# A change to a kernel

A Trainium2 kernel in Tile for eight cores. Each change is traced through the code before it is run; then its result is given, and at the end why.

## The inputs

From the reference program:

~~~python
kernel_name = 'mk_seq_preln_d2_jaxref_r8_4c7b14'
~~~

The reference program's inputs, by name, type and shape, before any split over the cores:

~~~text
L0_attn_z: bfloat16 [4, 1024, 128]
L0_attn_W_qkv: bfloat16 [384, 128]
L0_ffn_w_gate: bfloat16 [352, 128]
L0_ffn_w_up: bfloat16 [352, 128]
L0_ffn_w_down: bfloat16 [128, 352]
L1_attn_w_qkv: bfloat16 [384, 128]
L1_attn_w_out: bfloat16 [128, 128]
L1_attn_b_out: bfloat16 [128]
L1_ffn_router_w: bfloat16 [128, 8]
L1_ffn_w1: bfloat16 [8, 128, 512]
L1_ffn_w2: bfloat16 [8, 512, 128]
L1_ffn_bias: bfloat16 [1, 1, 128]
~~~

## The kernel

This version passes the check below.

~~~python
import ml_dtypes
import numpy as np
import concourse.bass as bass
import concourse.tile as tile
from concourse import mybir
F32 = mybir.dt.float32
BF = mybir.dt.bfloat16
I32 = mybir.dt.int32
U32 = mybir.dt.uint32
AF = mybir.ActivationFunctionType
OP = mybir.AluOpType
AX = mybir.AxisListType
NPBF = ml_dtypes.bfloat16
SCALE = float(1.0 / np.sqrt(np.float32(8.0)))
EPS = 1e-5
SAFE = 75.0
GROUPS = [list(range(8))]
def input_shard_spec():
    return {"L0_attn_z": (("core_a", "core_b"), None, None)}
def _consts():
    ident = np.eye(128, dtype=np.float32)
    padp = np.zeros((128, 4, 144), np.float32)
    for j in range(4):
        for g in range(4):
            for d in range(8):
                padp[32 * j + d, g, 32 * j + 8 * g + d] = 1.0
            padp[32 * j + 8, g, 128 + 4 * j + g] = 1.0
    e8 = np.zeros((128, 32), np.float32)
    e8[:, 8] = 1.0
    blk = np.zeros((128, 16), np.float32)
    for r in range(128):
        blk[r, r // 8] = 1.0
    gmask = np.zeros((128, 8), np.float32)
    jmask = np.zeros((128, 2), np.float32)
    for r in range(128):
        gmask[r, (r // 8) % 8] = 1.0
        jmask[r, (r // 32) % 2] = 1.0
    ones = np.zeros((128, 1), np.float32)
    ones[8::32] = 1.0
    io8 = np.tile(np.arange(8, dtype=np.float32)[None], (128, 1))
    big = np.concatenate([padp.reshape(128, 576), e8, blk], axis=1).astype(NPBF)
    small = np.concatenate([np.ones((128, 1)), gmask, jmask, ones, io8], axis=1).astype(np.float32)
    return ident.astype(NPBF), big, small
def _rot_tables():
    i = np.arange(4, dtype=np.float32)
    theta = (np.float32(10000.0) ** (np.float32(-2.0) * (i - np.float32(1.0)) / np.float32(8))).astype(np.float32)
    m = np.arange(1024, dtype=np.float32)
    ang = (m[:, None] * theta).astype(np.float32)
    c = np.cos(ang).astype(np.float32)
    s = np.sin(ang).astype(np.float32)
    rows = (np.arange(128) % 8) // 2
    cf = c[:, rows].T
    sf = s[:, rows].T
    out = np.zeros((2, 128, 2, 2, 512), np.float32)
    for par in range(2):
        for r in range(2):
            pr = par if r == 0 else 1 - par
            out[par, :, r, 0] = cf[:, pr::2]
            out[par, :, r, 1] = sf[:, pr::2]
    return out.astype(NPBF)
def _masks():
    k = np.arange(128)[:, None]
    q = np.arange(128)[None]
    big = np.float32(3.3e38)
    out = np.zeros((2, 128, 2, 128), np.float32)
    for par in range(2):
        out[par, :, 0] = np.where(k <= q, big, 0)
        out[par, :, 1] = np.where(k < q, big, 0) if par == 0 else np.where(k <= q, big, 0)
    return out.astype(NPBF)
def _rank_mats():
    k = np.arange(128)[:, None]
    q = np.arange(128)[None]
    strict = (k < q).astype(np.float32)
    incl = (k <= q).astype(np.float32)
    one = np.ones((128, 128), np.float32)
    out = np.zeros((8, 128, 3, 8, 128), np.float32)
    for c in range(8):
        for r in range(8):
            if r // 2 < c // 2:
                out[c, :, 0, r] = one
            if r // 2 == c // 2:
                out[c, :, 1, r] = one
                if r == c:
                    out[c, :, 2, r] = strict
                else:
                    out[c, :, 2, r] = strict if c % 2 == 0 else incl
    return out.astype(NPBF)
def kernel(tc: tile.TileContext, ins: dict, outs: list) -> None:
    nc = tc.nc
    PE, DVE, ACT, POOL, SP = nc.tensor, nc.vector, nc.scalar, nc.gpsimd, nc.sync
    out = outs[0]
    ident_np, big_np, small_np = _consts()
    ident_d = nc.inline_tensor(ident_np, name="c_ident")
    big_d = nc.inline_tensor(big_np, name="c_big")
    small_d = nc.inline_tensor(small_np, name="c_small")
    rot_d = nc.inline_tensor(_rot_tables(), name="c_rot")
    msk_d = nc.inline_tensor(_masks(), name="c_msk")
    rank_d = nc.inline_tensor(_rank_mats(), name="c_rank")
    from contextlib import ExitStack
    with ExitStack() as es:
        cp = es.enter_context(tc.tile_pool(name="cp", bufs=1))
        wk = es.enter_context(tc.tile_pool(name="wk", bufs=2))
        ep = es.enter_context(tc.tile_pool(name="ep", bufs=6))
        pp = es.enter_context(tc.tile_pool(name="pp", bufs=1, space=bass.MemoryType.PSUM))
        def ps_sc(name):
            return pp.tile([128, 2, 512], F32, tag="sc", bufs=3, name=name)
        def ps_av(name):
            return pp.tile([128, 512], F32, tag="av", bufs=1, name=name)
        def ps_ms(name):
            return pp.tile([128, 512], F32, tag="ms", bufs=1, name=name)
        ACT.preload_act_table_set("exp_and_others")
        z = ins["L0_attn_z"]
        x_all = cp.tile([128, 2, 4, 128], BF, name="x_all")
        zv = z[0].rearrange("(n p r) d -> r p n d", p=128, r=2)
        ident = cp.tile([128, 128], BF, name="ident")
        big = cp.tile([128, big_np.shape[1]], BF, name="big")
        small = cp.tile([128, small_np.shape[1]], F32, name="small")
        w0 = cp.tile([128, 3, 128], BF, name="w0")
        for h in range(2):
            for r in range(2):
                SP.dma_start(out=x_all[:, r, 2 * h : 2 * h + 2], in_=zv[r][:, 2 * h : 2 * h + 2])
        ACT.dma_start(out=ident[:], in_=ident_d[:, :])
        ACT.dma_start(out=w0[:], in_=ins["L0_attn_W_qkv"].rearrange("(c p) d -> p c d", p=128))
        SP.dma_start(out=small[:], in_=small_d[:, :])
        ACT.dma_start(out=big[:], in_=big_d[:, :])
        ident = ident[:]
        padp = big[:, 0:576].rearrange("p (g c) -> p g c", g=4)
        e8 = big[:, 576:608]
        blk16 = big[:, 608:624]
        allone = small[:, 0:1]
        gmask = small[:, 1:9]
        jmask = small[:, 9:11]
        onescol = small[:, 11:12]
        io8 = small[:, 12:20]
        pid_pe = PE.partition_id()
        par_pe = pid_pe % 2
        partner = (pid_pe + 1 - par_pe * 2).with_bounds(min_val=0, max_val=7)
        pid_sp = SP.partition_id()
        par_sp = pid_sp % 2
        wq_p = cp.tile([128, 4, 128], BF, name="wq_p")
        wk_p = cp.tile([128, 4, 128], BF, name="wk_p")
        mhalf = cp.tile([128, 4], F32, name="mhalf")
        e_t = cp.tile([128, 16], F32, name="e_t")
        vp0 = cp.tile([128, 2, 4, 16, 32], BF, name="vp0")
        negm = cp.tile([128, 4, 512], BF, name="negm")
        def ln_stats(blocks):
            nb = len(blocks)
            st = wk.tile([128, nb, 6], F32, tag=f"st{nb}", name="st")
            mv = wk.tile([128, nb, 2], F32, tag=f"mv{nb}", name="mv")
            rs = wk.tile([128, 2, nb], F32, tag=f"rs{nb}", name="rs")
            for i, b in enumerate(blocks):
                DVE.bn_stats(out=st[:, i, :], in_=b)
            for i in range(nb):
                DVE.bn_aggr(out=mv[:, i, :], in_=st[:, i, :])
            POOL.tensor_scalar(out=rs[:, 0, :], in0=mv[:, :, 1], scalar1=EPS, scalar2=None, op0=OP.add)
            POOL.tensor_tensor(out=rs[:, 1, :], in0=rs[:, 0, :], in1=mhalf[:, 0:nb], op=OP.pow)
            return mv, rs
        def ln_apply(o, x, mv, rs, i):
            DVE.tensor_scalar(
                out=o, in0=x, scalar1=mv[:, i, 0:1], scalar2=rs[:, 1, i : i + 1], op0=OP.subtract, op1=OP.mult
            )
        def fp4(x, o, cols, tag):
            nbk = cols // 16
            am = wk.tile([128, 2, nbk], F32, tag=tag + "am", name="am")
            s, inv = am[:, 0, :], am[:, 1, :]
            xb = x.rearrange("p (b k) -> p b k", k=16)
            DVE.tensor_reduce(out=s, in_=xb, axis=AX.X, op=OP.max, apply_absolute_value=True)
            DVE.tensor_scalar(out=s, in0=s, scalar1=1.0 / 6.0, scalar2=1e-12, op0=OP.mult, op1=OP.max)
            DVE.reciprocal(out=inv, in_=s)
            DVE.tensor_scalar(out=inv, in0=inv, scalar1=1.0 - 2.0**-22, scalar2=None, op0=OP.mult)
            v = wk.tile([128, cols], F32, tag=tag + "v", name="fv")
            m = wk.tile([128, cols], F32, tag=tag + "m", name="fm")
            vb = v[:].rearrange("p (b k) -> p b k", k=16)
            DVE.tensor_tensor(out=vb, in0=xb, in1=inv.unsqueeze(2).to_broadcast([128, nbk, 16]), op=OP.mult)
            DVE.tensor_scalar(
                out=m[:].bitcast(I32), in0=v[:].bitcast(I32), scalar1=0x7F800000, scalar2=None, op0=OP.bitwise_and
            )
            DVE.tensor_scalar(out=m[:], in0=m[:], scalar1=1.0, scalar2=1.5 * 2.0**22, op0=OP.max, op1=OP.mult)
            DVE.tensor_tensor(out=v[:], in0=v[:], in1=m[:], op=OP.add)
            DVE.tensor_tensor(out=v[:], in0=v[:], in1=m[:], op=OP.subtract)
            DVE.tensor_tensor(
                out=o.rearrange("p (b k) -> p b k", k=16),
                in0=vb,
                in1=s.unsqueeze(2).to_broadcast([128, nbk, 16]),
                op=OP.mult,
            )
        z0 = cp.tile([128, 2, 4, 128], BF, name="z0")
        zT = cp.tile([128, 2, 512], BF, name="zT")
        k0 = [cp.tile([128, 2, 512], BF, tag=f"k_{g}", name=f"k0_{g}") for g in range(4)]
        q0 = [cp.tile([128, 2, 512], BF, tag=f"q_{g}", name=f"q0_{g}") for g in range(4)]
        wq_c = cp.tile([128, 128], BF, name="wq_c")
        wk_c = cp.tile([128, 128], BF, name="wk_c")
        wv_c = cp.tile([128, 128], BF, name="wv_c")
        def fill_w0():
            w0t = ps_ms("w0t")
            for c in range(3):
                PE.matmul(w0t[:, c * 128 : (c + 1) * 128], lhsT=w0[:, c, :], rhs=ident, start=True, stop=True)
            wc_v = w0t[:, 0:384].rearrange("p (h w d) -> p w h d", w=3, d=8)
            wp_v = w0t[:, 0:384].rearrange("p (j g w d) -> p w g j d", j=4, g=4, w=3)
            h8 = lambda t: t[:].rearrange("p (h d) -> p h d", d=8)
            p8 = lambda t: t[:].rearrange("p g (j r) -> p g j r", j=4)[:, :, :, 0:8]
            for g in range(4):
                ACT.copy(out=p8(wk_p)[:, g], in_=wp_v[:, 1, g])
                ACT.copy(out=p8(wq_p)[:, g], in_=wp_v[:, 0, g])
            ACT.copy(out=h8(wv_c), in_=wc_v[:, 2])
            ACT.copy(out=h8(wq_c), in_=wc_v[:, 0])
            ACT.copy(out=h8(wk_c), in_=wc_v[:, 1])
        def q_proj(g, lo, hi, shift):
            qp = ps_ms("qp")
            PE.matmul(
                qp[:, lo:hi], lhsT=wq_p[:, g, :], rhs=zT[:, bass.ds(par_pe, 1), lo:hi], start=True, stop=not shift
            )
            if shift:
                PE.matmul(qp[:, lo:hi], lhsT=ident, rhs=negm[:, g, lo:hi], start=False, stop=True)
            for jp in range(2):
                DVE.tensor_scalar(
                    out=q0[g][:, jp, lo:hi], in0=qp[:, lo:hi], scalar1=jmask[:, jp : jp + 1], scalar2=None, op0=OP.mult
                )
        def k_proj(g, h, eng):
            lo, hi = h * 256, (h + 1) * 256
            kp = ps_ms("kp")
            for r in range(2):
                PE.matmul(
                    kp[:, r * 256 : (r + 1) * 256], lhsT=wk_p[:, g, :], rhs=zT[:, r, lo:hi], start=True, stop=True
                )
            kv = kp[:].rearrange("p (r c) -> p r c", r=2)
            if eng is ACT:
                ACT.activation(out=k0[g][:, :, lo:hi], in_=kv, func=AF.Identity, bias=onescol)
            else:
                DVE.tensor_scalar(out=k0[g][:, :, lo:hi], in0=kv, scalar1=onescol, scalar2=None, op0=OP.add)
        def v_proj(h):
            vps = ps_ms("vps")
            for r in range(2):
                for n in range(2):
                    c = r * 256 + n * 128
                    PE.matmul(
                        vps[:, c : c + 128],
                        lhsT=zT[:, r, (2 * h + n) * 128 : (2 * h + n + 1) * 128],
                        rhs=wv_c[:],
                        start=True,
                        stop=True,
                    )
            for r in range(2):
                DVE.tensor_copy(
                    out=vp0[:, r, 2 * h : 2 * h + 2, :, 0:8],
                    in_=vps[:, r * 256 : (r + 1) * 256].rearrange("p (n h d) -> p n h d", n=2, d=8),
                )
        bnd = cp.tile([16, 8], F32, name="bnd")
        flagi = cp.tile([1, 1], I32, name="flagi")
        def score_norms():
            for i in range(3):
                b = ps_ms("bk")
                if i < 2:
                    PE.matmul(b[:], lhsT=wk_c[:], rhs=zT[:, i, :], start=True, stop=True)
                else:
                    PE.matmul(b[:], lhsT=wq_c[:], rhs=zT[:, bass.ds(par_pe, 1), :], start=True, stop=True)
                sq = wk.tile([128, 512], BF, tag="sq", name="sq")
                DVE.tensor_copy(out=sq[:], in_=b[:])
                POOL.tensor_tensor(out=sq[:], in0=sq[:], in1=sq[:], op=OP.mult)
                nk = ps_ms("nk")
                PE.matmul(nk[0:16, :], lhsT=blk16, rhs=sq[:], start=True, stop=True)
                DVE.tensor_reduce(out=bnd[:, i : i + 1], in_=nk[0:16, :], axis=AX.X, op=OP.max)
        def score_flag():
            DVE.tensor_tensor(out=bnd[:, 3:4], in0=bnd[:, 0:1], in1=bnd[:, 1:2], op=OP.max)
            DVE.tensor_tensor(out=bnd[:, 4:5], in0=bnd[:, 3:4], in1=bnd[:, 2:3], op=OP.mult)
            DVE.tensor_scalar(
                out=bnd[:, 5:6], in0=bnd[:, 4:5], scalar1=(SAFE / SCALE) ** 2, scalar2=None, op0=OP.is_gt
            )
            bs = ps_ms("bs")
            PE.matmul(bs[0:1, 0:1], lhsT=bnd[:, 5:6], rhs=allone[0:16, :], start=True, stop=True)
            return DVE.tensor_copy(out=flagi[:], in_=bs[0:1, 0:1])
        def find_max():
            for g in range(4):
                if g > 1:
                    k_proj(g, 0, DVE)
                    k_proj(g, 1, DVE)
                q_proj(g, 0, 512, False)
                mx = wk.tile([128, 4, 128], BF, tag="mx_f", bufs=1, name="mx_f")
                DVE.memset(mx[:], 0.0)
                for n in range(4):
                    for j in range(4):
                        fs = ps_sc("fs")
                        for r in range(2):
                            PE.matmul(
                                fs[:, r, :],
                                lhsT=q0[g][32 * j : 32 * j + 32, j % 2, n * 128 : (n + 1) * 128],
                                rhs=k0[g][32 * j : 32 * j + 32, r, :],
                                start=True,
                                stop=True,
                                tile_position=(32 * j, 0),
                            )
                        DVE.tensor_reduce(
                            out=mx[:, n, 32 * j + 8 : 32 * j + 9], in_=fs[:], axis=AX.XY, op=OP.max, negate=True
                        )
                    ft = ps_ms("ft")
                    PE.matmul(ft[:, 0:128], lhsT=mx[:, n, :], rhs=ident, start=True, stop=True)
                    DVE.tensor_copy(out=negm[:, g, n * 128 : (n + 1) * 128], in_=ft[:, 0:128])
        pend = []
        def flush():
            while pend:
                pend.pop(0)()
        def pair(av, g, kt, qf, vt, n, qlo, qn, first, last, mask, after=None, into=None):
            es = []
            for jp in range(2):
                ps = ps_sc("s")
                psv = ps[:].rearrange("p a (r c) -> p a r c", r=2)
                for r in range(2):
                    for t in range(2):
                        PE.matmul(
                            psv[:, t, r, 0:qn],
                            lhsT=kt[64 * t : 64 * t + 64, r, n * 128 : (n + 1) * 128],
                            rhs=qf(jp)[64 * t : 64 * t + 64, qlo : qlo + qn],
                            start=True,
                            stop=True,
                            tile_position=(64 * t, 0),
                        )
                e = into[jp] if into else ep.tile([128, 2, 2, 256], BF, tag="e", name="e")
                ACT.activation(out=e[:, :, :, 0:qn], in_=psv[:, :, :, 0:qn], func=AF.Exp, scale=SCALE)
                if mask:
                    DVE.tensor_tensor(
                        out=e[:, :, :, 0:128],
                        in0=e[:, :, :, 0:128],
                        in1=msk[:].unsqueeze(1).to_broadcast([128, 2, 2, 128]),
                        op=OP.min,
                    )
                es.append(e)
            flush()
            def weigh():
                alo = qlo % 256
                for r in range(2):
                    for t in range(2):
                        for jp in range(2):
                            j = jp + 2 * t
                            PE.matmul(
                                av[32 * j : 32 * j + 32, alo : alo + qn],
                                lhsT=e8 if vt is None else vt[:, r, n, 4 * j + g, :],
                                rhs=es[jp][:, t, r, 0:qn],
                                start=first and r == 0,
                                stop=last and r == 1,
                                tile_position=(0, 32 * j),
                                skip_group_check=True,
                            )
                if after is not None:
                    after()
            if into is None:
                pend.append(weigh)
            return es
        def finish(av, g, ys, part=None):
            if part is None:
                DVE.tensor_copy(out=ys[:, g, :], in_=av[:, 0:256])
            else:
                DVE.tensor_tensor(out=ys[:, g, :], in0=av[:, 0:256], in1=part, op=OP.add)
        def normalise(ys, out_t):
            ps = ps_ms("op")
            for b in range(2):
                for g in range(4):
                    PE.matmul(
                        ps[:, b * 144 : (b + 1) * 144],
                        lhsT=ys[:, g, b * 128 : (b + 1) * 128],
                        rhs=padp[:, g, :],
                        start=g == 0,
                        stop=g == 3,
                    )
            pv = ps[:, 0:288].rearrange("p (b c) -> p b c", b=2)
            rd = wk.tile([128, 2, 16], F32, tag="rd", name="rd")
            DVE.reciprocal(out=rd[:], in_=pv[:, :, 128:144])
            DVE.tensor_tensor(
                out=out_t[:].rearrange("p b (h d) -> p b h d", d=8),
                in0=pv[:, :, 0:128].rearrange("p b (h d) -> p b h d", d=8),
                in1=rd[:].unsqueeze(3).to_broadcast([128, 2, 16, 8]),
                op=OP.mult,
            )
        def l0_units(s, g, ys):
            avs = []
            def one(n, into=None):
                if n == 0 and not avs:
                    avs.append(ps_av("av"))
                av = avs[0]
                return pair(
                    av, g, k0[g], lambda jp: q0[g][:, jp, :], vp0, n, s * 256, 256, n == 0, n == 3, False,
                    (lambda: finish(av, g, ys)) if n == 3 else None, into,
                )
            return [lambda into=None, n=n: one(n, into) for n in range(4)]
        def run(thunks, hooks=None, last=True):
            for i, t in enumerate(thunks):
                t()
                if hooks and i in hooks:
                    hooks[i]()
            if last:
                flush()
        def transpose2(x, tag):
            ps = ps_ms("tp")
            for b in range(2):
                PE.matmul(ps[:, b * 128 : (b + 1) * 128], lhsT=x[:, b, :], rhs=ident, start=True, stop=True)
            o = wk.tile([128, 256], BF, tag=tag, name="tps")
            DVE.tensor_copy(out=o[:], in_=ps[:, 0:256])
            return o
        hq = [cp.tile([128, 384], BF, name=f"hq{b}") for b in range(2)]
        def prep_weights():
            wqz = cp.tile([128, 1152], BF, name="wqz")
            POOL.memset(wqz[:, 1120:1152], 0.0)
            for lo, hi in ((0, 352), (352, 704), (704, 1056), (1056, 1120)):
                fp4(wall[:, lo:hi], wqz[:, lo:hi], hi - lo, "fh" if hi - lo == 352 else "fl")
            wgu = cp.tile([128, 2, 352], BF, name="wgu")
            for i in range(2):
                ps = ps_ms("wtp")
                for c in range(3):
                    PE.matmul(
                        ps[:, c * 128 : (c + 1) * 128],
                        lhsT=wqz[:, i * 384 + c * 128 : i * 384 + (c + 1) * 128],
                        rhs=ident,
                        start=True,
                        stop=True,
                    )
                DVE.tensor_copy(out=wgu[:, i, :], in_=ps[:, 0:352])
            wdt = cp.tile([128, 3, 128], BF, name="wdt")
            ps = ps_ms("wtp")
            for c in range(3):
                PE.matmul(
                    ps[:, c * 128 : (c + 1) * 128],
                    lhsT=wqz[:, 768 + c * 128 : 896 + c * 128],
                    rhs=ident,
                    start=True,
                    stop=True,
                )
            DVE.tensor_copy(out=wdt[:], in_=ps[:, 0:384].rearrange("p (c d) -> p c d", c=3))
            for b in range(2):
                POOL.memset(hq[b][:, 352:384], 0.0)
            w1t = cp.tile([128, 3, 128], BF, name="w1t")
            w1x = cp.tile([128, 2, 128], BF, name="w1x")
            ps = ps_ms("wtp")
            for c in range(3):
                PE.matmul(ps[:, c * 128 : (c + 1) * 128], lhsT=wl1[:, c, :], rhs=ident, start=True, stop=True)
            DVE.tensor_copy(out=w1t[:], in_=ps[:, 0:384].rearrange("p (c d) -> p c d", c=3))
            pv = ps[:, 0:256].rearrange("p (c h i) -> p c h i", c=2, i=2)
            xv = w1x[:].rearrange("p c (h i) -> p c h i", i=2)
            DVE.tensor_copy(out=xv[:, :, :, 0], in_=pv[:, :, :, 1])
            DVE.tensor_scalar(out=xv[:, :, :, 1], in0=pv[:, :, :, 0], scalar1=-1.0, scalar2=None, op0=OP.mult)
            wot = cp.tile([128, 128], BF, name="wot")
            ps = ps_ms("wtp")
            PE.matmul(ps[:, 0:128], lhsT=wo_n[:], rhs=ident, start=True, stop=True)
            DVE.tensor_copy(out=wot[:], in_=ps[:, 0:128])
            return wgu, wdt, w1t, w1x, wot
        x2 = [cp.tile([128, 2, 128], F32, name=f"x2_{s}") for s in range(2)]
        z3T = [cp.tile([128, 256], BF, name=f"z3T_{s}") for s in range(2)]
        z3e = [cp.tile([128, 8, 256], BF, name=f"z3e_{s}") for s in range(2)]
        kk = cp.tile([128, 2, 512], BF, name="kk")
        kr = cp.tile([128, 2, 512], BF, name="kr")
        qm = [[cp.tile([128, 1024], BF, name=f"qm_0{jp}") for jp in range(2)], None]
        qr = [[cp.tile([128, 1024], BF, name=f"qr_0{jp}") for jp in range(2)], None]
        def ffn(s, yn):
            x1 = cp.tile([128, 2, 128], F32, name=f"x1_{s}")
            normalise(yn, x1)
            DVE.tensor_tensor(out=x1[:], in0=x1[:], in1=x_own[:, 2 * s : 2 * s + 2, :], op=OP.add)
            mv, rs = ln_stats([x1[:, b, :] for b in range(2)])
            zf = wk.tile([128, 2, 128], F32, tag="zf", bufs=1, name="zf")
            for b in range(2):
                ln_apply(zf[:, b, :], x1[:, b, :], mv, rs, b)
            xq = wk.tile([128, 2, 128], BF, tag="xq", bufs=1, name="xq")
            fp4(zf[:].rearrange("p b c -> p (b c)"), xq[:].rearrange("p b c -> p (b c)"), 256, "fx")
            xqT = transpose2(xq, "xqT")
            yield
            hT = wk.tile([128, 2, 3, 128], BF, tag="hT", bufs=1, name="hT")
            gus = []
            for b in range(2):
                gu = ps_sc("gu")
                for i in range(2):
                    PE.matmul(
                        gu[:, i, 0:352],
                        lhsT=xqT[:, b * 128 : (b + 1) * 128],
                        rhs=wgu[:, i, :],
                        start=True,
                        stop=True,
                    )
                ex = wk.tile([128, 352], F32, tag="ex", name="ex")
                ACT.activation(out=ex[:], in_=gu[:, 0, 0:352], func=AF.Tanh, scale=0.5)
                gus.append((gu, ex))
            for b in range(2):
                gu, ex = gus[b]
                h = wk.tile([128, 352], F32, tag="h", name="h")
                DVE.scalar_tensor_tensor(
                    out=ex[:], in0=ex[:], scalar=1.0, in1=gu[:, 0, 0:352], op0=OP.add, op1=OP.mult
                )
                DVE.scalar_tensor_tensor(
                    out=h[:], in0=ex[:], scalar=0.5, in1=gu[:, 1, 0:352], op0=OP.mult, op1=OP.mult
                )
                gus[b] = h
            for b in range(2):
                fp4(gus[b][:], hq[b][:, 0:352], 352, "fh")
                tp = ps_ms("htp")
                for c in range(3):
                    PE.matmul(
                        tp[:, c * 128 : (c + 1) * 128],
                        lhsT=hq[b][:, c * 128 : (c + 1) * 128],
                        rhs=ident,
                        start=True,
                        stop=True,
                    )
                DVE.tensor_copy(out=hT[:, b], in_=tp[:, 0:384].rearrange("p (c d) -> p c d", c=3))
            dp = ps_ms("dp")
            for b in range(2):
                for c in range(3):
                    PE.matmul(
                        dp[:, b * 128 : (b + 1) * 128],
                        lhsT=hT[:, b, c, :],
                        rhs=wdt[:, c, :],
                        start=c == 0,
                        stop=c == 2,
                    )
            DVE.tensor_tensor(
                out=x2[s][:], in0=dp[:, 0:256].rearrange("p (b c) -> p b c", b=2), in1=x1[:], op=OP.add
            )
            mv, rs = ln_stats([x2[s][:, b, :] for b in range(2)])
            z3 = wk.tile([128, 2, 128], BF, tag="z3", bufs=1, name="z3")
            for b in range(2):
                ln_apply(z3[:, b, :], x2[s][:, b, :], mv, rs, b)
            tp = ps_ms("z3tp")
            for b in range(2):
                PE.matmul(tp[:, b * 128 : (b + 1) * 128], lhsT=z3[:, b, :], rhs=ident, start=True, stop=True)
            DVE.tensor_copy(out=z3T[s][:], in_=tp[:, 0:256])
            with tc.collective(replica_groups=GROUPS, shared_outs=[z3e[s][:]], sems=1) as cc:
                (recv,) = cc.sems
                inc = cc.remote_dma_broadcast_einops(
                    z3e[s][:], z3T[s][:], remote_sem=recv, repeat="R p f -> S p R f"
                )
                cc.wait_inc(recv, inc, acquire=[z3e[s][:]])
        qsrc = [[None, None], [None, None]]
        def l1_proj(s, r):
            src = z3T[s][:] if r == 0 else z3e[s][:, bass.ds(partner, 1), :]
            cs = slice(s * 256, (s + 1) * 256)
            lo = 0 if r == 0 else 1
            C = rot[:, r, 0, cs]
            S = rot[:, r, 1, cs]
            a = ps_ms("pa")
            for c in range(lo, 2):
                PE.matmul(a[:, c * 256 : (c + 1) * 256], lhsT=w1t[:, c, :], rhs=src, start=True, stop=True)
            DVE.tensor_copy(out=kk[:, r, cs], in_=a[:, 256:512])
            if r == 0:
                qa = wk.tile([128, 256], BF, tag="qa", name="qa")
                qb = wk.tile([128, 256], BF, tag="qb", name="qb")
                DVE.tensor_copy(out=qa[:], in_=a[:, 0:256])
            b = ps_ms("pb")
            for c in range(lo, 2):
                PE.matmul(b[:, c * 256 : (c + 1) * 256], lhsT=w1x[:, c, :], rhs=src, start=True, stop=True)
            t1 = wk.tile([128, 2, 256], BF, tag="rt1", name="rt1")
            t2 = wk.tile([128, 2, 256], BF, tag="rt2", name="rt2")
            DVE.tensor_tensor(
                out=t2[:, lo:2, :],
                in0=b[:].rearrange("p (c t) -> p c t", c=2)[:, lo:2, :],
                in1=S.unsqueeze(1).to_broadcast([128, 2 - lo, 256]),
                op=OP.mult,
            )
            DVE.tensor_tensor(out=t1[:, 1, :], in0=kk[:, r, cs], in1=C, op=OP.mult)
            DVE.tensor_tensor(out=kr[:, r, cs], in0=t1[:, 1, :], in1=t2[:, 1, :], op=OP.add)
            if r == 0:
                DVE.tensor_tensor(out=t1[:, 0, :], in0=qa[:], in1=C, op=OP.mult)
                DVE.tensor_tensor(out=qb[:], in0=t1[:, 0, :], in1=t2[:, 0, :], op=OP.add)
                qsrc[s] = [qa, qb]
            v = ps_ms("pv")
            if r == 0:
                for n in range(2):
                    PE.matmul(
                        v[:, n * 128 : (n + 1) * 128],
                        lhsT=z3T[s][:, n * 128 : (n + 1) * 128],
                        rhs=w1t[:, 2, :],
                        start=True,
                        stop=True,
                    )
            else:
                for n in range(2):
                    PE.matmul(
                        v[:, n * 128 : (n + 1) * 128],
                        lhsT=z3e[s][:, bass.ds(partner, 1), n * 128 : (n + 1) * 128],
                        rhs=w1t[:, 2, :],
                        start=True,
                        stop=True,
                    )
            DVE.tensor_copy(
                out=vp1[:, r, 2 * s : 2 * s + 2, :, 0:8],
                in_=v[:, 0:256].rearrange("p (n h d) -> p n h d", n=2, d=8),
            )
        def l1_masks(s, g, eng):
            for dst, x in zip((qm[s], qr[s]), qsrc[s]):
                for jp in range(2):
                    i = 4 * jp + g
                    eng.tensor_scalar(
                        out=dst[jp][:, g * 256 : (g + 1) * 256],
                        in0=x[:],
                        scalar1=gmask[:, i : i + 1],
                        scalar2=None,
                        op0=OP.mult,
                    )
        def l1_units(s, g, num_ns, den_ns, after):
            todo = [("den", n) for n in den_ns] + [("num", n) for n in num_ns]
            avs = []
            def one(i):
                if i == 0:
                    avs.append(ps_av("av"))
                av = avs[0]
                kind, n = todo[i]
                first, last = i == 0, i == len(todo) - 1
                den = kind == "den"
                lo = 0 if den else max(n * 128 - s * 256, 0)
                qt = qm[s] if den else qr[s]
                pair(
                    av, g, kk if den else kr,
                    lambda jp: qt[jp][:, g * 256 : (g + 1) * 256],
                    None if den else vp1, n, lo, 256 - lo, first, last, not den and n >= 2 * s,
                    (lambda: after(av, g)) if last else None,
                )
            return [lambda i=i: one(i) for i in range(len(todo))]
        fin = [cp.tile([128, 2, 128], BF, name=f"fin_{s}") for s in range(2)]
        fall = [cp.tile([128, 8, 2, 128], BF, name=f"fall_{s}") for s in range(2)]
        x3b = [cp.tile([128, 2, 128], F32, name=f"x3b_{s}") for s in range(2)]
        z4T = [None, None]
        oh = cp.tile([128, 4, 2, 8], BF, name="oh")
        pk = cp.tile([128, 4, 2], F32, name="pk")
        def post_attn(s, yn):
            yt = wk.tile([128, 2, 128], BF, tag="yt", bufs=1, name="yt")
            normalise(yn, yt)
            yT = transpose2(yt, "yT")
            ops = ps_ms("wo")
            for b in range(2):
                PE.matmul(
                    ops[:, b * 128 : (b + 1) * 128],
                    lhsT=yT[:, b * 128 : (b + 1) * 128],
                    rhs=wot[:],
                    start=True,
                    stop=True,
                )
            ps = ops[:, 0:256].rearrange("p (b c) -> p b c", b=2)
            x3 = cp.tile([128, 2, 128], F32, name=f"x3_{s}")
            DVE.tensor_tensor(
                out=x3[:], in0=x2[s][:], in1=bo[:].unsqueeze(1).to_broadcast([128, 2, 128]), op=OP.add
            )
            DVE.tensor_tensor(out=x3[:], in0=ps, in1=x3[:], op=OP.add)
            DVE.tensor_tensor(
                out=x3b[s][:], in0=x3[:], in1=mb[:].unsqueeze(1).to_broadcast([128, 2, 128]), op=OP.add
            )
            mv, rs = ln_stats([x3[:, b, :] for b in range(2)])
            z4 = wk.tile([128, 2, 128], BF, tag="z4", bufs=1, name="z4")
            for b in range(2):
                ln_apply(z4[:, b, :], x3[:, b, :], mv, rs, b)
            z4T[s] = transpose2(z4, "z4T")
            lp = ps_ms("lp")
            for b in range(2):
                PE.matmul(
                    lp[:, b * 8 : (b + 1) * 8],
                    lhsT=z4T[s][:, b * 128 : (b + 1) * 128],
                    rhs=rw[:],
                    start=True,
                    stop=True,
                )
            lg = wk.tile([128, 2, 8], F32, tag="lg", name="lg")
            DVE.tensor_copy(out=lg[:], in_=lp[:, 0:16].rearrange("p (b e) -> p b e", b=2))
            v8 = wk.tile([128, 2, 8], F32, tag="v8", name="v8")
            ix = wk.tile([128, 2, 8], U32, tag="ix", name="ix")
            for b in range(2):
                DVE.max(out=v8[:, b, :], in_=lg[:, b, :])
                DVE.max_index(out=ix[:, b, :], in_max=v8[:, b, :], in_values=lg[:, b, :])
            ixf = wk.tile([128, 2, 8], F32, tag="ixf", name="ixf")
            DVE.tensor_copy(out=ixf[:], in_=ix[:])
            DVE.tensor_tensor(
                out=oh[:, 2 * s : 2 * s + 2],
                in0=io8.unsqueeze(1).unsqueeze(1).to_broadcast([128, 2, 2, 8]),
                in1=ixf[:, :, 0:2].unsqueeze(3).to_broadcast([128, 2, 2, 8]),
                op=OP.is_equal,
            )
            DVE.tensor_tensor(
                out=d8[:, 2 * s : 2 * s + 2, :],
                in0=v8[:],
                in1=v8[:, :, 0:1].to_broadcast([128, 2, 8]),
                op=OP.subtract,
            )
            POOL.tensor_tensor(
                out=d8[:, 2 * s : 2 * s + 2, :].rearrange("p b e -> p (b e)"),
                in0=e_t[:],
                in1=d8[:, 2 * s : 2 * s + 2, :].rearrange("p b e -> p (b e)"),
                op=OP.pow,
            )
            sm = wk.tile([128, 2], F32, tag="smx", name="smx")
            DVE.tensor_reduce(out=sm[:], in_=d8[:, 2 * s : 2 * s + 2, :], axis=AX.X, op=OP.add)
            DVE.reciprocal(out=sm[:], in_=sm[:])
            DVE.tensor_tensor(
                out=pk[:, 2 * s : 2 * s + 2, :],
                in0=d8[:, 2 * s : 2 * s + 2, 0:2],
                in1=sm[:].unsqueeze(2).to_broadcast([128, 2, 2]),
                op=OP.mult,
            )
        d8 = cp.tile([128, 4, 8], F32, name="d8")
        hTm = [[None] * 8, [None] * 8]
        def moe_up(s):
            for e in range(8):
                ps = ps_sc("mu")
                for c in range(4):
                    PE.matmul(
                        ps[:, c // 2, (c % 2) * 256 : (c % 2) * 256 + 256],
                        lhsT=w1s[:, e, c * 128 : (c + 1) * 128],
                        rhs=z4T[s][:],
                        start=True,
                        stop=True,
                    )
                hT = cp.tile([128, 4, 256], BF, tag=f"k_{e}" if s == 0 and e < 4 else f"hm_{s}_{e}", name=f"hm_{s}_{e}")
                ACT.activation(
                    out=hT[:], in_=ps[:].rearrange("p a (b t) -> p (a b) t", b=2), func=AF.Gelu_apprx_tanh
                )
                hTm[s][e] = hT
        gate = cp.tile([128, 4, 8], F32, name="gate")
        def gating():
            ohg = cp.tile([128, 8, 64], BF, name="ohg")
            ohf = oh[:].rearrange("p n k e -> p (n k e)")
            with tc.collective(replica_groups=GROUPS, shared_outs=[ohg[:]], sems=1) as cc:
                (recv,) = cc.sems
                inc = cc.remote_dma_broadcast_einops(ohg[:], ohf, remote_sem=recv, repeat="R p f -> S p R f")
                cc.wait_inc(recv, inc, acquire=[ohg[:]])
            rk = ps_ms("rk")
            for i in range(3):
                for r in range(8):
                    PE.matmul(
                        rk[:, i * 64 : (i + 1) * 64],
                        lhsT=rkm[:, i, r, :],
                        rhs=ohg[:, r, :],
                        start=r == 0,
                        stop=r == 7,
                    )
            pre = wk.tile([128, 4, 16], F32, tag="pre", bufs=1, name="pre")
            DVE.tensor_reduce(
                out=pre[:, 0, :], in_=rk[:, 0:64].rearrange("p (n c) -> p c n", n=4), axis=AX.X, op=OP.add
            )
            for n in range(3):
                DVE.tensor_tensor(
                    out=pre[:, n + 1, :], in0=pre[:, n, :], in1=rk[:, 64 + n * 16 : 80 + n * 16], op=OP.add
                )
            pf = pre[:].rearrange("p n c -> p (n c)")
            DVE.tensor_tensor(out=pf, in0=pf, in1=rk[:, 128:192], op=OP.add)
            kp_ = wk.tile([128, 4, 2, 8], F32, tag="kept", bufs=1, name="kept")
            DVE.scalar_tensor_tensor(
                out=kp_[:].rearrange("p n k e -> p (n k e)"),
                in0=pf,
                scalar=512.0,
                in1=ohf,
                op0=OP.is_lt,
                op1=OP.mult,
            )
            DVE.tensor_tensor(
                out=kp_[:], in0=kp_[:], in1=pk[:].unsqueeze(3).to_broadcast([128, 4, 2, 8]), op=OP.mult
            )
            DVE.tensor_tensor(out=gate[:], in0=kp_[:, :, 0, :], in1=kp_[:, :, 1, :], op=OP.add)
        def moe_down(s):
            for half in range(2):
                if half:
                    two = ps_sc("md")
                    ps = [two[:, b, :] for b in range(2)]
                else:
                    ps = [ps_ms("md")[:], ps_av("md")[:]]
                for b in range(2):
                    for i in range(4):
                        for c in range(4):
                            PE.matmul(
                                ps[b][:, i * 128 : (i + 1) * 128],
                                lhsT=hTm[s][half * 4 + i][:, c, b * 128 : (b + 1) * 128],
                                rhs=w2s[:, half * 4 + i, c, :],
                                start=c == 0,
                                stop=c == 3,
                            )
                for i in range(4):
                    for b in range(2):
                        e = half * 4 + i
                        DVE.scalar_tensor_tensor(
                            out=fin[s][:, b, :] if e == 7 else x3b[s][:, b, :],
                            in0=ps[b][:, i * 128 : (i + 1) * 128],
                            scalar=gate[:, 2 * s + b, e : e + 1],
                            in1=x3b[s][:, b, :],
                            op0=OP.mult,
                            op1=OP.add,
                        )
            with tc.collective(replica_groups=GROUPS, shared_outs=[fall[s][:]], sems=1) as cc:
                (recv,) = cc.sems
                inc = cc.remote_dma_broadcast_einops(
                    fall[s][:].rearrange("p r b d -> p r (b d)"),
                    fin[s][:].rearrange("p b d -> p (b d)"),
                    remote_sem=recv,
                    repeat="R p f -> S p R f",
                )
                cc.wait_inc(recv, inc, acquire=[fall[s][:]])
            ov = out.rearrange("b (n p r) d -> b p r n d", p=128, r=2)
            for b in range(4):
                (SP if b % 2 else ACT).dma_start(
                    out=ov[b][:, :, 2 * s : 2 * s + 2, :], in_=fall[s][:, 2 * b : 2 * b + 2, :, :]
                )
        def ys_tile():
            return wk.tile([128, 4, 256], BF, tag="yn", name="yn")
        ysw = ys_tile()
        EN = mybir.EngineType
        def vp0_fill(n):
            POOL.memset(vp0[:, :, n], 0.0)
            return POOL.memset(vp0[:, :, n, :, 8:9], 1.0)
        def blocks(h):
            return [(r, n) for r in range(2) for n in (2 * h, 2 * h + 1)]
        def normed(h, lns):
            zt = ps_sc("zt")
            for i, (r, n) in enumerate(blocks(h)):
                ln_apply(z0[:, r, n, :], x_all[:, r, n, :], *lns[h], i)
                PE.matmul(zt[:, r, (n % 2) * 128 : (n % 2 + 1) * 128], lhsT=z0[:, r, n, :], rhs=ident, start=True, stop=True)
            return zt
        with tc.manual_schedule(engines={EN.PE, EN.DVE, EN.Activation, EN.Pool}):
            POOL.memset(mhalf[:], -0.5)
            POOL.memset(wk_p[:], 0.0)
            POOL.memset(wq_p[:], 0.0)
            vp0_fill(0)
            lns = []
            for h in range(2):
                lns.append(ln_stats([x_all[:, r, n, :] for r, n in blocks(h)]))
            for n in range(1, 4):
                vp0_fill(n)
            POOL.memset(e_t[:], float(np.e))
            a_pool = POOL.memset(negm[:], 0.0)
            fill_w0()
            zt = normed(0, lns)
            ACT.copy(out=zT[:, :, 0:256], in_=zt[:, :, 0:256])
            k_proj(0, 0, ACT)
            q_proj(0, 0, 256, False)
            us = l0_units(0, 0, ysw)
            es = [us[0]()]
            zt = normed(1, lns)
            v_proj(0)
            DVE.tensor_copy(out=zT[:, :, 256:512], in_=zt[:, :, 0:256])
            es.append(us[1]())
            k_proj(0, 1, DVE)
            v_proj(1)
            es.append(us[2]())
            k_proj(1, 0, DVE)
            q_proj(1, 0, 256, False)
            score_norms()
            es.append(us[3]())
            k_proj(1, 1, DVE)
            a_dve = score_flag()
            unsafe = nc.values_load(flagi[0:1, 0:1], min_val=0, max_val=16)
            with tc.If(unsafe > 0):
                kept = pend[:]
                pend.clear()
                find_max()
                for g in range(2):
                    q_proj(g, 0, 256, True)
                for n in range(3):
                    us[n]()
                flush()
                us[3](es[3])
                pend[:] = kept
        with tc.issue_after(a_dve.ins), tc.issue_after(a_pool.ins):
            x_own = cp.tile([128, 4, 128], BF, name="x_own")
            SP.dma_start(out=x_own[:], in_=zv[bass.ds(par_sp, 1)].rearrange("r p n d -> p (r n) d"))
            wall = cp.tile([128, 1120], BF, name="wall")
            vp1 = cp.tile([128, 2, 4, 16, 32], BF, name="vp1")
            POOL.memset(wall[96:128, 256:384], 0.0)
            POOL.memset(wall[96:128, 640:768], 0.0)
            POOL.memset(vp1[:], 0.0)
            for i, nm_ in enumerate(("L0_ffn_w_gate", "L0_ffn_w_up")):
                w = ins[nm_]
                SP.dma_start(
                    out=wall[:, i * 384 : i * 384 + 256].rearrange("p (c d) -> p c d", c=2),
                    in_=w[0:256, :].rearrange("(c p) d -> p c d", p=128),
                )
                SP.dma_start(out=wall[0:96, i * 384 + 256 : i * 384 + 384], in_=w[256:352, :])
            SP.dma_start(out=wall[:, 768:1120], in_=ins["L0_ffn_w_down"][:, :])
            wl1 = cp.tile([128, 3, 128], BF, name="wl1")
            SP.dma_start(out=wl1[:], in_=ins["L1_attn_w_qkv"].rearrange("(c p) d -> p c d", p=128))
            wo_n = cp.tile([128, 128], BF, name="wo_n")
            SP.dma_start(out=wo_n[:], in_=ins["L1_attn_w_out"][:, :])
            bo = cp.tile([128, 128], BF, name="bo")
            SP.dma_start(out=bo[:], in_=ins["L1_attn_b_out"][:].partition_broadcast(128))
            mb = cp.tile([128, 128], BF, name="mb")
            SP.dma_start(out=mb[:], in_=ins["L1_ffn_bias"].rearrange("a b d -> (a b d)").partition_broadcast(128))
            rot = cp.tile([128, 2, 2, 512], BF, name="rot")
            SP.dma_start(out=rot[:], in_=rot_d[bass.ds(par_sp, 1)].rearrange("o p r t c -> p (o r) t c"))
            msk = cp.tile([128, 2, 128], BF, name="msk")
            SP.dma_start(out=msk[:], in_=msk_d[bass.ds(par_sp, 1)].rearrange("o p r c -> p (o r) c"))
            rw = cp.tile([128, 8], BF, name="rw")
            SP.dma_start(out=rw[:], in_=ins["L1_ffn_router_w"][:, :])
            w1s = cp.tile([128, 8, 512], BF, name="w1s")
            w2s = cp.tile([128, 8, 4, 128], BF, name="w2s")
            SP.dma_start(out=w1s[:], in_=ins["L1_ffn_w1"].rearrange("e h f -> h e f"))
            SP.dma_start(out=w2s[:], in_=ins["L1_ffn_w2"].rearrange("e (c p) h -> p e c h", p=128))
            rkm = cp.tile([128, 3, 8, 128], BF, name="rkm")
            SP.dma_start(out=rkm[:], in_=rank_d[bass.ds(pid_sp, 1)].rearrange("o p t r c -> p (o t) r c"))
        for g in range(1, 4):
            if g > 1:
                k_proj(g, 0, DVE)
                k_proj(g, 1, DVE)
                q_proj(g, 0, 256, True)
            run(l0_units(0, g, ysw), last=g == 3)
        for g in range(4):
            q_proj(g, 256, 512, True)
        with tc.issue_after(a_dve.ins), tc.issue_after(a_pool.ins):
            wgu, wdt, w1t, w1x, wot = prep_weights()
        f = ffn(0, ysw)
        next(f)
        ysw = ys_tile()
        run([t for g in range(4) for t in l0_units(1, g, ysw)], {4: lambda: next(f, None)})
        l1_proj(0, 0)
        l1_masks(0, 0, DVE)
        for g in range(1, 4):
            l1_masks(0, g, POOL)
        l1_proj(0, 1)
        f = ffn(1, ysw)
        next(f)
        part = cp.tile([128, 4, 256], F32, name="part")
        def save(av, g):
            DVE.tensor_copy(out=part[:, g, :], in_=av[:, 0:256])
        run([t for g in range(4) for t in l1_units(0, g, [0, 1], [0, 1], save)], {5: lambda: next(f, None)})
        qm[1] = [cp.tile([128, 1024], BF, tag=f"q_{jp}", name=f"qm_1{jp}") for jp in range(2)]
        qr[1] = [cp.tile([128, 1024], BF, tag=f"q_{2 + jp}", name=f"qr_1{jp}") for jp in range(2)]
        l1_proj(1, 0)
        l1_proj(1, 1)
        ysw = ys_tile()
        run([t for g in range(4) for t in l1_units(0, g, [], [2, 3], lambda av, g: finish(av, g, ysw, part[:, g, :]))])
        for g in range(4):
            l1_masks(1, g, POOL)
        post_attn(0, ysw)
        ysb = ys_tile()
        run([t for g in range(4) for t in l1_units(1, g, [0, 1, 2, 3], [0, 1, 2, 3], lambda av, g: finish(av, g, ysb))])
        post_attn(1, ysb)
        moe_up(0)
        moe_up(1)
        gating()
        moe_down(0)
        moe_down(1)
~~~

## The check

Each version is built for the chip and then run in the instruction-level simulator with its race detector on. The run must end, and the outputs must be finite and agree with the reference within bounds. A version can fail by a data race, a semaphore race, a deadlock, NaN or inf, wrong values, a read of memory that it has not written, or a refusal by the build. The simulator fills memory that was never written with NaN and refuses most reads of bytes that still belong to an earlier tile. Tile gives a tile its slot at its first write; tiles of one tag take their slots in the order in which the code first writes them, while other ready work may be reordered; a deadlock over slots is found when the kernel is built. The race detector takes semaphore waits and drains, with what follows from them, as order. Queue order serves between TensorE's matmuls and transposes, except in the row-tile case below; on another engine it does not order a compute instruction's write after an earlier compute instruction's read, whatever the distance. It also counts as data races, when nothing orders them, two engines on one PSUM bank and 32-partition quadrant, reads included; two matmuls from different row tiles of one tiling mode into one bank and quadrant; and two Pool instructions in which different Q7 cores both read or both write the same 16 partitions, the cores being counted from each operand's start partition. A wait on an engine's compute instruction covers its earlier compute instructions. Most reads of SBUF or PSUM bytes last written under another tensor's name are refused, padding included.

## Change 1, to the kernel above

~~~diff
--- before.py
+++ after.py
@@ -13,7 +13,7 @@
 NPBF = ml_dtypes.bfloat16
 SCALE = float(1.0 / np.sqrt(np.float32(8.0)))
 EPS = 1e-5
-SAFE = 75.0
+SAFE = 72.0
 GROUPS = [list(range(8))]
 def input_shard_spec():
     return {"L0_attn_z": (("core_a", "core_b"), None, None)}
@@ -205,8 +205,8 @@
             ACT.copy(out=h8(wv_c), in_=wc_v[:, 2])
             ACT.copy(out=h8(wq_c), in_=wc_v[:, 0])
             ACT.copy(out=h8(wk_c), in_=wc_v[:, 1])
-        def q_proj(g, lo, hi, shift):
-            qp = ps_ms("qp")
+        def q_proj(g, lo, hi, shift, alloc=ps_ms):
+            qp = alloc("qp")
             PE.matmul(
                 qp[:, lo:hi], lhsT=wq_p[:, g, :], rhs=zT[:, bass.ds(par_pe, 1), lo:hi], start=True, stop=not shift
             )
@@ -247,19 +247,20 @@
                 )
         bnd = cp.tile([16, 8], F32, name="bnd")
         flagi = cp.tile([1, 1], I32, name="flagi")
-        def score_norms():
-            for i in range(3):
-                b = ps_ms("bk")
-                if i < 2:
-                    PE.matmul(b[:], lhsT=wk_c[:], rhs=zT[:, i, :], start=True, stop=True)
-                else:
-                    PE.matmul(b[:], lhsT=wq_c[:], rhs=zT[:, bass.ds(par_pe, 1), :], start=True, stop=True)
-                sq = wk.tile([128, 512], BF, tag="sq", name="sq")
-                DVE.tensor_copy(out=sq[:], in_=b[:])
-                POOL.tensor_tensor(out=sq[:], in0=sq[:], in1=sq[:], op=OP.mult)
-                nk = ps_ms("nk")
-                PE.matmul(nk[0:16, :], lhsT=blk16, rhs=sq[:], start=True, stop=True)
-                DVE.tensor_reduce(out=bnd[:, i : i + 1], in_=nk[0:16, :], axis=AX.X, op=OP.max)
+        sqs = [None] * 3
+        def score_squares(i):
+            b = ps_ms("bk")
+            if i < 2:
+                PE.matmul(b[:], lhsT=wk_c[:], rhs=zT[:, i, :], start=True, stop=True)
+            else:
+                PE.matmul(b[:], lhsT=wq_c[:], rhs=zT[:, bass.ds(par_pe, 1), :], start=True, stop=True)
+            sqs[i] = wk.tile([128, 512], BF, tag="sq", bufs=3, name="sq")
+            DVE.tensor_copy(out=sqs[i][:], in_=b[:])
+            return POOL.tensor_tensor(out=sqs[i][:], in0=sqs[i][:], in1=sqs[i][:], op=OP.mult)
+        def score_norms(i):
+            nk = ps_ms("nk")
+            PE.matmul(nk[0:16, :], lhsT=blk16, rhs=sqs[i][:], start=True, stop=True)
+            DVE.tensor_reduce(out=bnd[:, i : i + 1], in_=nk[0:16, :], axis=AX.X, op=OP.max)
         def score_flag():
             DVE.tensor_tensor(out=bnd[:, 3:4], in0=bnd[:, 0:1], in1=bnd[:, 1:2], op=OP.max)
             DVE.tensor_tensor(out=bnd[:, 4:5], in0=bnd[:, 3:4], in1=bnd[:, 2:3], op=OP.mult)
@@ -271,9 +272,6 @@
             return DVE.tensor_copy(out=flagi[:], in_=bs[0:1, 0:1])
         def find_max():
             for g in range(4):
-                if g > 1:
-                    k_proj(g, 0, DVE)
-                    k_proj(g, 1, DVE)
                 q_proj(g, 0, 512, False)
                 mx = wk.tile([128, 4, 128], BF, tag="mx_f", bufs=1, name="mx_f")
                 DVE.memset(mx[:], 0.0)
@@ -819,33 +817,49 @@
             zt = normed(0, lns)
             ACT.copy(out=zT[:, :, 0:256], in_=zt[:, :, 0:256])
             k_proj(0, 0, ACT)
-            q_proj(0, 0, 256, False)
-            us = l0_units(0, 0, ysw)
-            es = [us[0]()]
             zt = normed(1, lns)
+            q_proj(0, 0, 256, False, ps_av)
+            us = [l0_units(0, g, ysw) for g in range(4)]
+            us[0][0]()
+            DVE.tensor_copy(out=zT[:, :, 256:512], in_=zt[:, :, 0:256])
+            k_proj(0, 1, DVE)
             v_proj(0)
-            DVE.tensor_copy(out=zT[:, :, 256:512], in_=zt[:, :, 0:256])
-            es.append(us[1]())
-            k_proj(0, 1, DVE)
+            us[0][1]()
             v_proj(1)
-            es.append(us[2]())
             k_proj(1, 0, DVE)
+            us[0][2]()
             q_proj(1, 0, 256, False)
-            score_norms()
-            es.append(us[3]())
             k_proj(1, 1, DVE)
-            a_dve = score_flag()
+            us[0][3]()
+            us[1][0]()
+            for i in range(3):
+                a_pool = score_squares(i)
+                if i == 2:
+                    k_proj(2, 0, DVE)
+                us[1][i + 1]()
+            k_proj(2, 1, DVE)
+            q_proj(2, 0, 256, False)
+            us[2][0]()
+            for i in range(3):
+                score_norms(i)
+                if i == 2:
+                    a_dve = score_flag()
+                    k_proj(3, 0, DVE)
+                    k_proj(3, 1, DVE)
+                    q_proj(3, 0, 256, False)
+                held = us[2][i + 1]()
             unsafe = nc.values_load(flagi[0:1, 0:1], min_val=0, max_val=16)
             with tc.If(unsafe > 0):
                 kept = pend[:]
                 pend.clear()
                 find_max()
-                for g in range(2):
+                for g in range(4):
                     q_proj(g, 0, 256, True)
-                for n in range(3):
-                    us[n]()
+                for g in range(3):
+                    for n in range(4 if g < 2 else 3):
+                        us[g][n]()
                 flush()
-                us[3](es[3])
+                us[2][3](held)
                 pend[:] = kept
         with tc.issue_after(a_dve.ins), tc.issue_after(a_pool.ins):
             x_own = cp.tile([128, 4, 128], BF, name="x_own")
@@ -883,12 +897,7 @@
             SP.dma_start(out=w2s[:], in_=ins["L1_ffn_w2"].rearrange("e (c p) h -> p e c h", p=128))
             rkm = cp.tile([128, 3, 8, 128], BF, name="rkm")
             SP.dma_start(out=rkm[:], in_=rank_d[bass.ds(pid_sp, 1)].rearrange("o p t r c -> p (o t) r c"))
-        for g in range(1, 4):
-            if g > 1:
-                k_proj(g, 0, DVE)
-                k_proj(g, 1, DVE)
-                q_proj(g, 0, 256, True)
-            run(l0_units(0, g, ysw), last=g == 3)
+        run(us[3])
         for g in range(4):
             q_proj(g, 256, 512, True)
         with tc.issue_after(a_dve.ins), tc.issue_after(a_pool.ins):
@@ -896,7 +905,7 @@
         f = ffn(0, ysw)
         next(f)
         ysw = ys_tile()
-        run([t for g in range(4) for t in l0_units(1, g, ysw)], {4: lambda: next(f, None)})
+        run([t for g in range(4) for t in l0_units(1, g, ysw)], {5: lambda: next(f, None)})
         l1_proj(0, 0)
         l1_masks(0, 0, DVE)
         for g in range(1, 4):
~~~

### Trace

1. Hunks, in order.
 - `SAFE` goes from 75.0 to 72.0; it feeds one immediate in `score_flag`.
 - `q_proj` gains `alloc=ps_ms`, so `qp` may come from tag "ms" or "av" (PSUM, one slot each).
 - `score_norms` is split into `score_squares(i)` and `score_norms(i)`; tag "sq" goes to 3 slots, with tiles kept in `sqs`.
 - `find_max` drops `k_proj(g, 0/1)` for g > 1.
 - The scheduled block is rewritten: groups 0, 1 and 2 run before the `tc.If`; `us` becomes a list of four unit lists; the If replays groups 0, 1 and 2; `held` replaces `es[3]`.
 - The loop over g = 1..3 after the loads becomes `run(us[3])`.
 - The hook index of the first `ffn` moves from 4 to 5.

2. `SAFE`. The immediate `(SAFE / SCALE) ** 2` becomes smaller, so the flag trips slightly earlier. The exponent bound only gets tighter. Closed.

3. `q_proj(0, 0, 256, False, ps_av)`. The tile is [128, 512] F32, one bank in either tag. It is written by PE and read by two DVE `tensor_scalar`s. The next "av" tile is the group 0 accumulator, whose first write is in `weigh` of `us[0][0]`, run by the `flush()` in `us[0][1]`. By then both reads of `qp` stand earlier in the code, so its release precedes that write. Closed by the order of those lines.

4. "sc" slots around `zt = normed(1, lns)`. Three slots: zt of h=0, zt of h=1, then the two "s" tiles of `us[0][0]`. The first s takes slot three; the second needs the first zt released, which needs only `ACT.copy(out=zT[:, :, 0:256], ...)`, earlier on ACT. The second zt is read by `DVE.tensor_copy(out=zT[:, :, 256:512], ...)`, which needs nothing from the later scores. Closed.

5. Are the keys and queries written before use? `us[0][0]` and `us[0][1]` read key columns 0..255, from `k_proj(0, 0, ACT)`. `us[0][2]` reads columns 256..383, written by `k_proj(0, 1, DVE)` after zT's second half. `v_proj(0)` precedes the weigh of `us[0][0]`, which runs in `us[0][1]`. `v_proj(1)` precedes `us[0][2]`, and the weigh of n = 2 comes later. Group 1 has both key halves and its query before `us[1][0]`; group 2 has `k_proj(2, 0)` in trip i = 2, then `k_proj(2, 1)` and `q_proj(2, ...)`. Group 3 is filled in trip i = 2 of the second loop, ahead of the If, so `find_max` finds `k0[2]` and `k0[3]` ready. Closed.

6. `score_squares` and `score_norms`. Three "sq" tiles are live between the loops, and the tag has three slots. DVE writes, POOL squares in place in SBUF, PE reads, all under the same tile name. `b` and `nk` pass through "ms" one at a time, each read before the next is written. All three columns of `bnd` are filled before `score_flag()` in i = 2. The growth is 1 KiB per partition. `a_pool` is rebound to the last Pool square, a legal argument of `issue_after`. Closed.

7. The accumulators in tag "av". `ps_av` has `bufs=1`. `l0_units` is unchanged:
 `if n == 0 and not avs:`
 `    avs.append(ps_av("av"))`
 `av = avs[0]`
 Each call of `l0_units` owns one `avs`, so group g gets one tile A_g, made on the first call of its unit 0 and reused by every later call of that unit list.
 By hand: `us[0][0]()` makes A0; its weighs run in the flushes of `us[0][1]`, `us[0][2]`, `us[0][3]` and `us[1][0]`; the last includes `finish`, which reads A0. `us[1][0]()` makes A1 and leaves its weigh pending. `us[1][1]()` flushes it: the matmul with `start=True` at r = 0 is A1's first write. Group 2 does the same with A2, first written in the flush of `us[2][1]`.

8. Is A0 free when A1 is first written? Before the If its last read is the `finish` of group 0, earlier on DVE. But inside the If:
 `for g in range(3):`
 `    for n in range(4 if g < 2 else 3):`
 `        us[g][n]()`
 For g = 0, n = 0, `avs` already holds A0, so no new tile is made. The flush in `us[0][1]` writes A0 again with PE, and the flush in `us[1][0]` reads it through `finish`. For g = 1 the same holds for A1, whose last weigh and `finish` run in the flush of `us[2][0]`. These instructions are traced whatever the flag holds at run time.

9. What the release of A0 then needs. A tile's release depends on all its accessors, and those include the instructions inside the If. A1 needs A0's only slot, so A1's first write must come after the If body's accesses to A0. Yet that write stands before the If, on PE, within `tc.manual_schedule(engines={EN.PE, EN.DVE, EN.Activation, EN.Pool})`, which keeps these engines in code order.

10. Can the order be bent? The If cannot move ahead of the wait: its condition is loaded from `flagi`, written by `score_flag()`, which follows the weighs of A1 and part of A2 in PE and DVE code order. The If itself is one unit for the scheduler. The cycle is: A1's first matmul waits for the release of A0; that release waits for the If's use of A0; the If waits for PE and DVE to pass A1's first matmul. It has no exit, and A2 adds a second such ring, with A1. The old code had only group 0 before and inside the If, so A0 stayed the one live "av" tile until the held weigh had run after it; group 1 got its tile later.

11. Remaining places. `held` is the pair of "e" tiles from `us[2][3]`; with 6 slots in "ep", the If's replays can use the other four. `pend` holds only the weigh of `us[2][3]` on entry, is saved in `kept`, and `run(us[3])` flushes it first. The removed shifted `q_proj` for g = 2, 3 is covered by `q_proj(g, 0, 256, True)` for all four in the If; on the safe path `negm` is zero, so the unshifted query is the same. The hook at 5 comes after `ys_tile()` and only moves where the ffn's second part is issued. All close.

12. Weighing. The only fault found is the slot ring of "av" in steps 7 to 10. It does not depend on data or on timing, since the If body is traced unconditionally, and it is met at build time before any numbers exist. Were the slot handed over regardless, the replay would share bytes with a newer tile, a lesser possibility. The forecast is a deadlock over the single "av" slot, reported when the kernel is built.

Verdict before the run: it deadlocks (chance of passing: 4 in 100).

### Result

The version deadlocked.

~~~text
concourse.bass_interp.DeadlockException: Deadlock detected!
Tile av_365 (needed by I-408, InstMatmult from kernel.py::332) is waiting for a slot of tag 'av' (without tag= or offset=, a tile's tag is its name) of pool 'pp' (bufs=1); all of that tag's slots are held by av_253.
If the tiles on a line above must be live at the same time, raise bufs= for their tag or give some of them another tag.
Core 0, ins I-409, InstMatmult from kernel.py::332 deadlocked waiting for instruction I-408, InstMatmult from kernel.py::332 to start in instruction I-409
Core 0, ins I-410, InstMatmult from kernel.py::332 deadlocked waiting for instruction I-409, InstMatmult from kernel.py::332 to start in instruction I-410
Core 0, ins I-412, InstMatmult from kernel.py::332 deadlocked waiting for instruction I-410, InstMatmult from kernels/tile_own_9
~~~

## Trying a fix

Step 10 found this ring: `av_365`, needed by `I-408`, is likely A1, and `av_253` is A0, kept by the replay. A2 must also outlive the If, and PSUM's eight banks are full, so replayed groups must accumulate in the tile that the held weigh uses.

~~~diff
--- before.py
+++ after.py
@@ -369,6 +369,6 @@
                 op=OP.mult,
             )
-        def l0_units(s, g, ys):
-            avs = []
+        def l0_units(s, g, ys, avs=None):
+            avs = [] if avs is None else avs
             def one(n, into=None):
                 if n == 0 and not avs:
@@ -820,5 +820,6 @@
             zt = normed(1, lns)
             q_proj(0, 0, 256, False, ps_av)
-            us = [l0_units(0, g, ysw) for g in range(4)]
+            av0 = []
+            us = [l0_units(0, g, ysw, av0) for g in range(4)]
             us[0][0]()
             DVE.tensor_copy(out=zT[:, :, 256:512], in_=zt[:, :, 0:256])
~~~

The four first-half groups now share one accumulator tile, so no slot changes hands between the first weigh and the end of `run(us[3])`. Each group's `start=True` matmuls follow the previous `finish` by Tile's tracking of the tile, in the If too. No space is added. The "e" tiles need at most six slots in the replay: two held, two pending, two new. A hidden fault elsewhere in the new block remains the main risk. Chance of passing: 87 in 100.

The patched version passed the check.

The pass confirms that sharing `av0` breaks the ring; no run tests the two hunks apart, and the patched version was not run on a chip. The patch cures the fault. It gives up only separate accumulators, which one slot kept apart in time anyway. The try's "must accumulate in the tile that the held weigh uses" is too strong: tag "ms" has its own bank, so fresh accumulators for replayed groups 0 and 1 could go there.

## Why change 1 failed

The rule is that a tile's slot is released after all its accessors, those traced inside the If included. The single slot of the tag comes from the message, the rest from Tile's release rule. Before the change only group 0's units ran ahead of the If and were replayed inside it. Its held weigh ran afterwards, and group 1's first matmul into its accumulator came later still, so the slot had no taker before the If.

On a chip. The build stops while the instructions are being ordered, so no program exists and nothing reaches a chip.

The trace in hindsight. The forecast was right, and by the real cause. Steps 7 to 10 decided it.

The remark in step 10, "A2 adds a second such ring, with A1", also fits the code, since `us[1]` is replayed too; the message reports one waiting tile, so the run does not show that second ring. Sharing one accumulator removes both.

The result settles that the build does not hand the slot over, the lesser possibility left in step 12. The patched version's pass supports the closures of steps 2 to 6 and 11, whose lines the patch leaves alone.

To carry over. When work before a conditional is replayed inside it through a closure that keeps its tile, count that tile as live until the conditional ends, and check that its tag has slots enough for it and for the other tiles of that tag that are live in between; with one slot, and `tc.manual_schedule` keeping the writing engine and the conditional in code order, none may be first written there.
